# A change to a kernel

A Trainium2 kernel in raw Bass. Each change is traced through the code before it is run; then its result is given, and at the end why.

## The inputs

From the reference program:

~~~python
kernel_name = 'mk_adaln_d2_jaxref_r8_cc6af1'
~~~

The reference program's inputs, by name, type and shape:

~~~text
L0_attn_x: float32 [16, 256, 128]
L0_attn_Wq: float32 [128, 128]
L0_attn_Wk: float32 [128, 64]
L0_attn_Wv: float32 [128, 64]
L0_attn_Wo: float32 [128, 128]
L0_attn_head_scales: float32 [8]
L0_attn_head_dirs: float32 [8, 3]
L0_ffn_ln1_w: float32 [128]
L0_ffn_ln2_w: float32 [128]
L0_ffn_Wq: float32 [128, 128]
L0_ffn_Wk: float32 [128, 32]
L0_ffn_Wv: float32 [128, 32]
L0_ffn_Wo: float32 [128, 128]
L0_ffn_Wr: float32 [128, 8]
L0_ffn_Wg: float32 [8, 128, 256]
L0_ffn_Wu: float32 [8, 128, 256]
L0_ffn_Wd: float32 [8, 256, 128]
L0_c: float32 [16, 128]
L0_wmod: float32 [128, 768]
L1_attn_Wq: float32 [128, 128]
L1_attn_Wk: float32 [128, 128]
L1_attn_Wv: float32 [128, 128]
L1_attn_Wo: float32 [128, 128]
L1_ffn_Wr: float32 [128, 8]
L1_ffn_W1: float32 [8, 128, 512]
L1_ffn_W2: float32 [8, 512, 128]
L1_c: float32 [16, 128]
L1_wmod: float32 [128, 768]
~~~

## The kernel

This version passes the check below. Parts that the changes do not touch are left out, as marked.

~~~python
from contextlib import ExitStack
import numpy as np
import concourse.bass as bass
from concourse import mybir
ALU = mybir.AluOpType
ACT = mybir.ActivationFunctionType
F32 = mybir.dt.float32
F32R = mybir.dt.float32r
BF16 = mybir.dt.bfloat16
I32 = mybir.dt.int32
AX_X = mybir.AxisListType.X
P = 128
D = 128
S = 256
# ... lines 15 to 25 left out
class Attn:
    def __init__(self, index, layer, mod, heads, kv, causal, window, scale):
        self.index = index
# ... lines 29 to 35 left out
        self.scale = scale
# ... lines 37 to 41 left out
        self.first = NB * index
    def q_cols(self):
        return 384 if self.causal else 512
CFGS = [
# ... lines 46 to 49 left out
GROUPS = 4
# ... lines 51 to 67 left out
def select_constants():
    out = np.zeros((P, 3, 4, GROUPS, P), np.float32)
    for c in CFGS:
        for g in range(GROUPS):
# ... lines 72 to 80 left out
def max_place_constant():
    out = np.zeros((P, 2, GROUPS, P), np.float32)
    for c in CFGS[0:2]:
# ... lines 84 to 88 left out
def strip_constants():
    out = np.zeros((P, 2, 1 + 4 * 17), np.float32)
    for c in CFGS[0:2]:
# ... lines 92 to 97 left out
def expert_constants():
    out = np.zeros((P, 6, 8), np.float32)
# ... lines 100 to 103 left out
def adaln_two_layers(nc, a, out):
    with ExitStack() as ctx:
# ... lines 106 to 109 left out
        def sem(name):
            return ctx.enter_context(nc.semaphore(name))
# ... lines 112 to 115 left out
        ps_work = psum("ps_work", [P, 512])
        work = (ps_work[:], ps_four[:, 3, :])
        x_all = sb("x_all", [P, NB * BLK, D])
        res_all = sb("res_all", [P, NB * BLK, D])
        res_words = res_all[:].rearrange("p a d -> p (a d)")
        squares = res_words[:, 0:7 * P].rearrange("p (n m) -> p n m", n=7)
        ident_sb = sb("ident", [P, P])
        ident = ident_sb[:]
        ident_bf = sb("ident_bf", [P, P], BF16)
        masks = sb("masks", [P, 4, P], BF16)
        upper_ones = sb("upper_ones", [P, 2, P], BF16)
        rope = sb("rope", [P, 4, S])
        select = sb("select", [P, 4, GROUPS, P], F32R)
        max_place = sb("max_place", [P, 2, GROUPS, P], F32R)
        strips = sb("strips", [P, 2, 1 + 4 * 17])
        mod_t = sb("mod_t", [P, 2, 2, NB])
        expert_c = sb("expert_c", [P, 6, 8])
        half_neg = sb("half_neg", [P, 2])
        eps = sb("eps", [P, 2])
        one = sb("one", [P, 1])
        ln_w = sb("ln_w", [P, 2])
        silu_c = sb("silu_c", [P, 2, NB])
        c_rows = res_words[0:NB, 7 * P:9 * P].rearrange("p (n m) -> p n m", n=2)
        wmod = sb("wmod", [P, 2, 6 * D])
        wq = sb("wq", [P, 3, 2, D])
        kv_cols = [c.kv * c.hd for c in CFGS]
        wk_all = sb("wk_all", [P, 2 * sum(kv_cols)])
        wv_all = sb("wv_all", [P, sum(kv_cols)])
        wk = [wk_all[:, 2 * sum(kv_cols[:i]):2 * sum(kv_cols[:i + 1])].rearrange("p (t m) -> p t m", t=2)
              for i in range(3)]
        wv = [wv_all[:, sum(kv_cols[:i]):sum(kv_cols[:i + 1])] for i in range(3)]
        wo = sb("wo", [P, 3, D])
        dirs = sb("dirs", [8, 4])
        dir_rows = res_words[0:8, 9 * P:11 * P].rearrange("p (n m) -> p n m", n=2)
        dir_mix = sb("dir_mix", [P, D])
        wr = sb("wr", [P, 2, 8])
        wgu = sb("wgu", [P, 2, E0, F0])
        wg, wu = wgu[:, 0], wgu[:, 1]
# ... lines 154 to 167 left out
        h_t = h_both[:, 1]
# ... lines 169 to 171 left out
        q_st = sb("q_st", [P, RING, GROUPS, S], F32R)
        k_st = sb("k_st", [P, RING, GROUPS, S], F32R)
        v_all = sb("v_all", [P, RING * BLK * 16 * 9])
        v_tok = [v_all[:, 0:RING * BLK * c.kv * (c.hd + 1)].rearrange(
            "p (r k h e) -> p r k h e", r=RING, k=BLK, h=c.kv) for c in CFGS]
        row_max = sb("row_max", [P, 2, 3, 16])
        max_t = sb("max_t", [P, 2, S], F32R)
        attn_f32 = sb("attn_f32", [P, 4, 2, 512])
        probs = attn_f32[:, 0:2].rearrange("p a b c -> p (a b) c")
        o_strips = attn_f32[:, 2]
        recip = sb("recip", [P, 2, BLK * 16])
        o_both = sb("o_both", [P, 2, 2, S])
# ... lines 184 to 190 stand in the diff
        logits = rope_b[:].rearrange("p a s -> p (a s)")[:, 0:NB * BLK * 8].rearrange("p (k e) -> p k e", e=8)
        rt = mod[:].rearrange("p r a d -> p (r a d)").rearrange("p (n k e) -> p n k e", n=6, e=8)
        rt1 = sb("rt1", [P, 12, NB * BLK])
        one_hot = sb("one_hot", [P, NB * BLK, 8], BF16)
        slot_put = sb("slot_put", [P, NB * BLK], I32)
        slot_get = sb("slot_get", [P, NB * BLK], I32)
        weight_t = sb("weight_t", [P, 4, 8])
# ... lines 198 to 203 left out
        w1 = w12[:, 0:2 * F1].rearrange("p (s f) -> p s f", s=2)
        w2 = w12[:, 2 * F1:].rearrange("p (s f d) -> p s f d", s=2, f=F1 // P)
        rows_e = tanh_g.rearrange("p s (k d) -> p s k d", d=D)
        rows_t = gated
        hid_t = wgu[:].rearrange("p a e f -> p (a e f)").rearrange("p (s f t) -> p s f t", s=2, f=F1 // P)
        y_rows = act_t.rearrange("p s (k d) -> p s k d", d=D)
        y_all = attn_f32[:].rearrange("p a b (c d) -> p (a b c) d", d=D)
# ... lines 211 to 222 stand in the diff
        pro_pe = sem("pro_pe")
        pro_act = sem("pro_act")
        x_done = sem("x_done")
        res_done = sem("res_done")
        c_bcast_done = sem("c_bcast_done")
        mod_mm = sem("mod_mm")
        mod_out = sem("mod_out")
# ... lines 230 to 234 left out
        mv_done = sem("mv_done")
        var_done = sem("var_done")
# ... lines 237 to 245 left out
        ht_out = sem("ht_out")
# ... lines 247 to 258 left out
        sel_mm = sem("sel_mm")
# ... lines 260 to 297 left out
        rt_ht_out = sem("rt_ht_out")
# ... lines 299 to 322 left out
        ffn_mm = sem("ffn_mm")
        ffn_out = sem("ffn_out")
        ffn_store = [sem("ffn_store0"), sem("ffn_store1")]
        gathered = sem("gathered")
        y_gated = sem("y_gated")
        final_done = sem("final_done")
# ... lines 329 to 344 stand in the diff
            (wq[:, 2, 0, :], a["L1_attn_WqT"]), (wk[2][:, 0, :], a["L1_attn_WkT"]),
            (wv[2], a["L1_attn_WvT"]), (wo[:, 2, :], a["L1_attn_WoT"]),
            (wr[:, 0, :], a["L0_ffn_Wr"]), (wr[:, 1, :], a["L1_ffn_Wr"]),
            (wg, a["L0_ffn_Wg"].rearrange("e d f -> d e f")),
# ... lines 349 to 355 stand in the diff
        POST = ["combine", "ot", "y"]
        MAXIMA = ["rows", "place0", "place1"]
        BANK = {"mod": 0, "combine": 1, "ot": 0, "ht": 1, "y": 0, "q": 1, "k": 0, "qd": 1, "v": 0,
                "sel0": 1, "sel1": 0, "sel2": 1, "sel3": 0, "rows": 1, "place0": 0, "place1": 1}
        def slots(c, with_post, with_prep, with_next):
            prep = [n for n in PREP if n != "qd" or c.index == 0]
# ... lines 362 to 380 left out
        def at_least(eng, semaphore, value):
            if not isinstance(value, int) or value > 0:
                eng.wait_ge(semaphore, value)
        def n_of(c, b):
            return b + c.first
        def pairs_until(c, b):
            if isinstance(b, int) and b < 0:
# ... lines 388 to 398 left out
        def heads_until(c, b):
            if isinstance(b, int) and b < 0:
                return HEADS_BEFORE[c.index]
            return (b + 1) * c.heads + HEADS_BEFORE[c.index]
        def v_in_work(c):
            return work[BANK["v"]][:, 0:S].rearrange("p (k c) -> p k c", k=BLK)[:, :, 0:c.kv * c.hd].rearrange(
                "p k (h e) -> p k h e", e=c.hd)
        def flags(b):
            if not isinstance(b, int):
# ... lines 408 to 410 left out
        def block_of(x, i):
            return x[:, bass.ds(i, 1), :].rearrange("p o d -> p (o d)")
# ... lines 413 to 418 left out
        def sp_tail(sp):
            def load(e, s):
                at_least(sp, ffn_mm, e - 1)
                at_least(sp, xt_mm, e - 1)
                sp.dma_start(w1[:, s, :], a["L1_ffn_W1"][bass.ds(e, 1), :, :].rearrange("o d f -> d (o f)")
                             ).then_inc(ffn_load[s], 16)
                sp.dma_start(w2[:, s], a["L1_ffn_W2"][bass.ds(e, 1), :, :].rearrange("o (c p) d -> p (o c) d", p=P)
                             ).then_inc(ffn_load[s], 16)
                sp.dma_start(rows_e[:, s].rearrange("p k d -> p (k d)"),
                             slots_dram[bass.ds(e * CAP, CAP), :].rearrange("(p k) d -> p (k d)", p=P)
                             ).then_inc(ffn_load[s], 16)
            def store(e, s):
                sp.wait_ge(ffn_out, e + 1)
                sp.dma_start(y_dram[bass.ds(e * CAP, CAP), :].rearrange("(p k) d -> p (k d)", p=P),
                             y_rows[:, s].rearrange("p k d -> p (k d)")).then_inc(ffn_store[s], 16)
            sp.wait_ge(values_mm, heads_until(CFGS[2], NB - 1))
            sp.wait_ge(scattered, 16 * NB * BLK)
            load(0, 0)
            load(1, 1)
            with sp.Fori(0, E1 // 2 - 1) as g:
# ... lines 439 to 443 left out
            def put(b):
                sp.wait_ge(final_done, b + 1)
                sp.dma_start(OUT[:, bass.ds(b * BLK, BLK), :], x_all[:, bass.ds(b * BLK, BLK), :]
                             ).then_inc(out_store, 16)
            with sp.Fori(0, NB) as b:
                put(b)
            sp.wait_ge(out_store, 16 * NB)
# ... lines 451 to 471 left out
        def pool_moe(pool):
            pool_route(pool, 0)
            def chunk(t, s):
                pool.wait_ge(moe_gated, t + 1)
                xs = x_all[:, bass.ds(t * 4, 4), :]
# ... lines 477 to 480 left out
        def pool_route1(pool):
# ... lines 482 to 485 left out
            for k in range(NB * BLK):
                nc.gpsimd.indirect_dma_start(slots_dram[:], bass.IndirectOffsetOnAxis(ap=slot_put[:, k:k + 1], axis=0),
# ... lines 488 to 490 left out
            for k in range(NB * BLK):
                nc.gpsimd.indirect_dma_start(y_all[:, k, :], None, y_dram[:],
                                             bass.IndirectOffsetOnAxis(ap=slot_get[:, k:k + 1], axis=0)
                                             ).then_inc(gathered, 16)
        def act_prologue(act):
            act.wait_ge(pro_pe, 1)
            nc.scalar.activation(rt[:, 0, 0:2 * NB // 8, :].rearrange("p a b -> p (a b)"), ps_work[:, 0:2 * NB],
                                 ACT.Exp, scale=-1.0).then_inc(pro_act, 1)
        def act_route(act, layer):
            def entry(b, r2):
# ... lines 501 to 505 left out
                if layer == 0 and isinstance(b, int) and b == 0:
                    act.wait_ge(y_out, 2 * NB)
                if layer == 1 and isinstance(b, int) and b == 0:
                    act.wait_ge(y_out, 3 * NB)
                nc.scalar.copy(mod[:, r2].rearrange("p a d -> p (a d)"), ps_work[:, 0:3 * D]).then_inc(rt_mod_out, 1)
                if layer == 0:
                    act.wait_ge(res_done, b + 1)
                    at_least(act, rt_ht_mm, n - 1)
                    for k in range(BLK):
                        last = nc.scalar.activation(hn_tok[:, r2, k, :], block_of(res_all, b * BLK + k),
                                                    ACT.Square, scale=RSQRT_D, accum_out=ssq[:, r2, k:k + 1])
                    last.then_inc(rt_ssq, 1)
# ... lines 518 to 526 stand in the diff
                               ps_out[:, 0:BLK * 8].rearrange("p (k e) -> p k e", e=8)).then_inc(rt_logit, 1)
            entries(act, entry)
            act.wait_ge(rt_diff, layer + 1)
            nc.scalar.activation(rt[:, 1], rt[:, 0], ACT.Exp).then_inc(rt_exp, 1)
        def act_moe(act):
            act_route(act, 0)
            def chunk(t):
                for u in range(2 * E0):
# ... lines 535 to 537 left out
                    nc.scalar.activation(tanh_g[:, u % 2, :], ps_four[:, 2 * (u % 2), :], ACT.Tanh,
                                         scale=0.5).then_inc(tanh_done, 1)
# ... lines 540 to 542 left out
        def act_route1(act):
            act_route(act, 1)
            def expert(e, s):
                act.wait_ge(xt_mm, e + 1)
                at_least(act, up_mm, 4 * e - 4)
                nc.scalar.copy(rows_t[:, s, :], ps_work[:]).then_inc(xt_out, 1)
                for f in range(F1 // P):
                    act.wait_ge(up_mm, 4 * e + f + 1)
                    at_least(act, ffn_mm, e - 1)
                    nc.scalar.activation(hid_t[:, s, f, :], ps_four[:, f, :], ACT.Relu
                                         ).then_inc(relu_done, 1)
            for e in range(2):
                expert(e, e)
            with act.Fori(0, E1 // 2 - 1) as g:
                for s in range(2):
# ... lines 558 to 564 stand in the diff
                                    dirs[:, 0:3].unsqueeze(1).to_broadcast([8, 8, 3]), ALU.mult).then_inc(pro_dve, 1)
            dve.wait_ge(pro_dve, 2)
            nc.vector.tensor_scalar(dir_rows[:, 1, :], dir_rows[:, 0, :], dirs[:, 3:4], None,
                                    ALU.mult).then_inc(pro_dve, 1)
            dve.wait_ge(pro_act, 1)
            e = rt[:, 0, 0:2 * NB // 8, :].rearrange("p a b -> p (a b)")
            nc.vector.tensor_scalar(e, e, 1.0, None, ALU.add).then_inc(pro_dve, 1)
            dve.wait_ge(pro_dve, 4)
            nc.vector.reciprocal(e, e).then_inc(pro_dve, 1)
            dve.wait_ge(pro_dve, 5)
            nc.vector.tensor_tensor(silu_c[:].rearrange("p l b -> p (l b)"), ps_work[:, 0:2 * NB], e,
                                    ALU.mult).then_inc(pro_dve, 1)
            dve.wait_ge(pro_dve, 6)
            dve.wait_ge(pro_pe, 2)
            nc.vector.scalar_tensor_tensor(dir_mix[:], ident, 0.25, ps_work[:, P:2 * P], ALU.mult,
                                           ALU.add).then_inc(pro_dve, 1)
            dve.wait_ge(pro_pe, 3)
# ... lines 582 to 588 stand in the diff
                n = layer * NB + b
                if layer == 1:
                    dve.wait_ge(x_done, NB + b + 1)
                    for k in range(BLK):
                        last = nc.vector.bn_stats(stats6[:, r2, k, :], block_of(x_all, b * BLK + k))
                    last.then_inc(rt_stats, 1)
                    dve.wait_ge(rt_stats, b + 1)
                    at_least(dve, rt_mod_mm, n - 1)
                    if isinstance(b, int) and b < 2:
                        dve.wait_ge(mod_mm, (3 if layer else 2) * NB)
                    nc.vector.tensor_copy(c_bcast[:, r2, :], silu_c[:, layer, bass.ds(b, 1)].to_broadcast([P, P])
# ... lines 600 to 603 left out
                else:
                    at_least(dve, rt_mod_mm, n - 1)
                    if isinstance(b, int) and b < 2:
                        dve.wait_ge(mod_mm, (3 if layer else 2) * NB)
                    nc.vector.tensor_copy(c_bcast[:, r2, :], silu_c[:, layer, bass.ds(b, 1)].to_broadcast([P, P])
# ... lines 609 to 624 left out
                else:
                    for k in range(BLK):
                        last = nc.vector.tensor_scalar(hn_tok[:, r2, k, :], block_of(x_all, b * BLK + k),
# ... lines 628 to 644 left out
            index_down = expert_c[:, 0:1, :].to_broadcast(shape)
# ... lines 646 to 674 left out
            src, dst = 3, 4
            shift = 1
            while shift < n:
                link(nc.vector.tensor_copy(rt[:, dst, 0:shift], rt[:, src, 0:shift]))
                link(nc.vector.tensor_tensor(rt[:, dst, shift:], rt[:, src, shift:], rt[:, src, 0:n - shift], ALU.add))
                src, dst = dst, src
                shift *= 2
            link(nc.vector.tensor_tensor(rt[:, src], rt[:, src], counts, ALU.subtract))
            link(nc.vector.tensor_tensor(rt[:, src], rt[:, src], earlier, ALU.add))
            link(nc.vector.tensor_tensor(rt[:, src], rt[:, src], rt[:, 2], ALU.mult))
            link(nc.vector.tensor_reduce(rt1[:, 6, :], rt[:, src], AX_X, ALU.add))
            link(nc.vector.tensor_tensor(rt[:, 5], rt[:, 2], expert_c[:, 1:2, :].to_broadcast(shape), ALU.mult))
            link(nc.vector.tensor_reduce(rt1[:, 7, :], rt[:, 5], AX_X, ALU.add))
            token = expert_c[:, 2:6, :].rearrange("p a b -> p (a b)")
# ... lines 689 to 695 left out
        def dve_moe(dve):
            dve_route(dve, 0)
            def chunk(t, s):
# ... lines 699 to 724 left out
                nc.vector.tensor_copy(weight_t[:], rt[:, 2, bass.ds(t * 4, 4), :]).then_inc(weight_done, 1)
# ... lines 726 to 733 left out
                nc.vector.tensor_tensor(moe_y[:, s], acc[:], res_all[:, bass.ds(t * 4, 4), :], ALU.add
# ... lines 735 to 739 left out
                for k in range(2):
                    ins = nc.vector.tensor_tensor(moe_y[:, s, 2 * k:2 * k + 2, :], moe_y[:, s, 2 * k:2 * k + 2, :],
                                                  gates_all[:, bass.ds(t * 2 + k, 1), :].to_broadcast([P, BLK, D]),
# ... lines 743 to 749 left out
        def dve_route1(dve):
            dve_route(dve, 1)
            def expert(e, s):
                dve.wait_ge(ffn_mm, e + 1)
                if not isinstance(e, int) or e >= 2:
# ... lines 755 to 762 left out
            for b in range(NB):
                for k in range(BLK):
                    j = b * BLK + k
                    last = nc.vector.scalar_tensor_tensor(y_all[:, j, :], y_all[:, j, :], rt1[:, 3, j:j + 1],
                                                          gates_all[:, b, :], ALU.mult, ALU.mult)
                last.then_inc(y_gated, 1)
                dve.wait_ge(y_gated, b + 1)
# ... lines 770 to 776 stand in the diff
            last.then_inc(pro_pe, 1)
            pe.wait_ge(pro_dve, 6)
            nc.tensor.matmul(ps_work[:, P:2 * P], dir_rows[:, 0, :], dir_rows[:, 1, :], start=True, stop=True
                             ).then_inc(pro_pe, 1)
            pe.wait_ge(pro_dve, 7)
            for layer in range(2):
                for k in range(2):
                    last = nc.tensor.matmul(ps_work[:, (2 * layer + k) * NB:(2 * layer + k + 1) * NB],
                                            wmod[:, layer, k * D:(k + 1) * D], silu_c[:, layer, :],
# ... lines 786 to 793 stand in the diff
                n = layer * NB + b
                pe.wait_ge(rt_bcast, n + 1)
                if isinstance(b, int) and b == 0:
                    pe.wait_ge(y_out, (3 if layer else 2) * NB)
                at_least(pe, rt_ht_out, n)
                nc.tensor.matmul(ps_work[:, 0:3 * D], c_bcast[:, r2, :], wmod[:, layer, 3 * D:6 * D],
                                 start=True, stop=True).then_inc(rt_mod_mm, 1)
# ... lines 801 to 805 left out
                for k in range(BLK):
                    src = hn_tok[:, r2, k, :] if layer == 0 else h_tok[:, r2, k, :]
                    last = nc.tensor.transpose(ps_work[:, k * P:(k + 1) * P], src, ident)
                last.then_inc(rt_ht_mm, 1)
                pe.wait_ge(rt_ht_out, n + 1)
                at_least(pe, rt_logit, n)
                if isinstance(b, int) and b == 0:
                    pe.wait_ge(o_done, (3 if layer else 2) * NB)
                for k in range(BLK):
                    lhs = h_t[:, r2, k * P:(k + 1) * P]
                    last = nc.tensor.matmul(ps_out[:, k * 8:(k + 1) * 8], lhs, wr[:, layer, :], start=True, stop=True)
# ... lines 817 to 823 stand in the diff
                def up(u):
                    n = t * 2 * E0 + u
                    e, f = u // 2, u % 2
                    at_least(pe, act_done, n - 1)
                    for i, w in enumerate((wg, wu)):
                        last = nc.tensor.matmul(ps_four[:, 2 * f + i, :], w[:, e, f * P:(f + 1) * P], x_t,
# ... lines 830 to 850 left out
        def pe_route1(pe):
            pe_route(pe, 1)
            pe.wait_ge(rt_onehot, 1)
            pe.wait_ge(max_done, HEADS_BEFORE[2] + NB * CFGS[2].heads)
            hot = one_hot[:].rearrange("p k e -> p (k e)")
            n = NB * BLK * 8
            nc.tensor.matmul(ps_max[:, 0, 0:n], upper_ones[:, 0, :], hot, start=True, stop=True)
            nc.tensor.matmul(ps_max[:, 1, 0:n], upper_ones[:, 1, :], hot, start=True, stop=True).then_inc(rt_rank_mm, 1)
            def expert(e, s):
                pe.wait_ge(ffn_load[s], 24 * (e - s) + 48)
                at_least(pe, xt_out, e)
                for k in range(4):
                    last = nc.tensor.transpose(ps_work[:, k * P:(k + 1) * P], rows_e[:, s, k, :], ident)
# ... lines 864 to 875 left out
                last.then_inc(ffn_mm, 1)
            pe.wait_ge(routed, 1)
            for e in range(2):
                expert(e, e)
            with pe.Fori(0, E1 // 2 - 1) as g:
                for s in range(2):
# ... lines 882 to 902 stand in the diff
            sp_tail(sp)
        @block.gpsimd
        def _(pool):
            def ones_column(c):
                if c.index > 0:
                    pool.wait_ge(values_mm, HEADS_BEFORE[c.index])
                v = v_all[:, 0:RING * BLK * c.kv * (c.hd + 1)].rearrange("p (n e) -> p n e", e=c.hd + 1)
                nc.gpsimd.memset(v[:, :, c.hd:c.hd + 1], 1.0).then_inc(ones_ready, 1)
            nc.gpsimd.memset(zeros, 0.0).then_inc(zeros_ready, 1)
            nc.gpsimd.memset(half_neg[:], -0.5)
            nc.gpsimd.memset(eps[:], LN_EPS)
# ... lines 914 to 928 stand in the diff
                    dst = w[:, 1, :].rearrange("p (h e) -> p h e", e=c.hd)
                    if c.layer == 0:
                        nc.gpsimd.tensor_copy(dst[:, :, 0:half], src[:, :, half:])
                        last = nc.gpsimd.tensor_copy(dst[:, :, half:], src[:, :, 0:half])
# ... lines 933 to 950 stand in the diff
                    pool.wait_ge(mv_done, n + 1)
                    nc.gpsimd.tensor_tensor(var_eps[:, r2, :], mean_var[:, r2, :, 1], eps[:], ALU.add
                                            ).then_inc(var_done, 1)
                    pool.wait_ge(var_done, n + 1)
                    nc.gpsimd.tensor_tensor(rstd[:, r2, :], var_eps[:, r2, :], half_neg[:],
                                            ALU.pow).then_inc(rstd_done, 1)
# ... lines 957 to 971 left out
                if name in ("q", "k"):
# ... lines 973 to 976 left out
                    if c.index > 0 or i == 1:
                        at_least(pool, sel_mm, 4 * n)
# ... lines 979 to 988 left out
            def post(c, b, r, name):
                if name == "y" and c.index != 1:
                    pool.wait_ge(y_out, n_of(c, b) + 1)
                    xs = x_all[:, bass.ds(b * BLK, BLK), :]
                    nc.gpsimd.tensor_tensor(xs, xs, y_tok[:, r % 2], ALU.add).then_inc(x_done, 1)
            def maxima(c, b, r, name):
# ... lines 995 to 1005 stand in the diff
            def finish(c):
                post(c, NB - 1, (NB - 1) % RING, "y")
            run(pool, CFGS[0], start, segment, finish)
            run(pool, CFGS[1], start, segment, finish)
            pool_moe(pool)
            run(pool, CFGS[2], start, segment, finish)
            pool_route1(pool)
# ... lines 1013 to 1018 stand in the diff
                    act.wait_ge(mod_mm, n + 1)
                    at_least(act, y_out, n - RING + 1)
                    if c.index == 1:
                        nc.scalar.copy(mod[:, r].rearrange("p a d -> p (a d)"), work[BANK[name]][:, 0:3 * D]
                                       ).then_inc(mod_out, 1)
                        act.wait_ge(h_done, n - NB + 1)
                    else:
                        nc.scalar.copy(mod[:, r, 2, :], work[BANK[name]][:, 0:D]).then_inc(mod_out, 1)
                    if c.index == 1:
                        at_least(act, ht_mm, n - 1)
                        for k in range(BLK):
                            last = nc.scalar.activation(hn_tok[:, r2, k, :], h_tok[:, r, k, :], ACT.Square, scale=RSQRT_D,
                                                        accum_out=ssq[:, r2, k:k + 1])
                        last.then_inc(ssq_done, 1)
                if name == "ht":
# ... lines 1034 to 1040 stand in the diff
                                             scale=mod_t[:, c.layer, 1, bass.ds(b, 1)]).then_inc(ht_out, 1)
                if name == "qd":
                    act.wait_ge(qd_mm, n + 1)
                    at_least(act, sel_mm, 4 * n)
                    nc.scalar.copy(split[:, 0, 0, :], work[BANK[name]][:, 0:S]).then_inc(q_hi, 1)
                if name == "v":
                    act.wait_ge(v_mm, n + 1)
                    at_least(act, values_mm, heads_until(c, b - RING))
                    nc.scalar.copy(v_tok[c.index][:, r, :, :, 0:c.hd], v_in_work(c)).then_inc(v_out, 1)
                if name[:3] == "sel":
                    j = int(name[3])
                    act.wait_ge(sel_mm, 4 * n + j + 1)
                    if j % 2 == 0:
                        at_least(act, values_mm, heads_until(c, b - RING))
                    dst = (q_st, k_st)[j // 2][:, r, 2 * (j % 2):2 * (j % 2) + 2, :]
                    src = work[BANK[name]].rearrange("p (g s) -> p g s", g=2)
                    if j < 2:
                        nc.scalar.copy(dst, src).then_inc(sel_out, 1)
                    else:
                        nc.scalar.activation(dst, src, ACT.Identity, bias=strips[:, c.kind, 0:1]
                                             ).then_inc(sel_out, 1)
            def post(c, b, r, name):
                n, r2 = n_of(c, b), r % 2
                if name == "ot":
                    act.wait_ge(ot_mm, n + 1)
                    at_least(act, y_mm, n)
                    nc.scalar.copy(o_t[:, r2, :], work[BANK[name]][:, 0:S]).then_inc(ot_out, 1)
            def maxima(c, b, r, name):
                n, r2 = n_of(c, b), r % 2
                if name != "rows":
                    return
                act.wait_ge(mt_mm, n + 1)
# ... lines 1073 to 1080 stand in the diff
                        if name != "qd" or c.index == 0:
                            prep(c, b, b, name)
                maxima(c, 0, 0, "rows")
            def pair_out(c, b, p):
                base = 32 * (p % 4)
                act.wait_ge(values_mm, HEADS_BEFORE[c.index] + b * c.heads + 2 * p + 2)
                if p == 0:
                    at_least(act, combined, n_of(c, b))
                nc.scalar.copy(o_strips[base:base + c.hd + 1, p // 4, :], ps_out[0:c.hd + 1, :]
                               ).then_inc(strips_out, 1)
            def segment(c, b, r):
                w = c.q_cols()
                for h, (_, before, behind) in enumerate(slots(c, *flags(b))):
# ... lines 1094 to 1097 left out
                    nc.scalar.activation(probs[:, h % 4, 0:w], ps_exp[:, h % 3, 0:w], ACT.Exp, scale=c.scale
# ... lines 1099 to 1107 left out
            run(act, CFGS[0], start, segment, finish)
            run(act, CFGS[1], start, segment, finish)
            act_moe(act)
            run(act, CFGS[2], start, segment, finish)
            act_route1(act)
        @block.vector
        def _(dve):
            dve_prologue(dve)
            def prep(c, b, r, name):
# ... lines 1117 to 1123 stand in the diff
                        dve.wait_ge(moe_done, NB // 2)
                    for k in range(BLK):
                        last = nc.vector.bn_stats(stats6[:, r2, k, :], block_of(x_all, b * BLK + k))
                    last.then_inc(stats_done, 1)
                    dve.wait_ge(stats_done, n + 1)
                    at_least(dve, mod_mm, n - 1)
                    nc.vector.tensor_copy(c_bcast[:, r2, :], silu_c[:, c.layer, bass.ds(b, 1)].to_broadcast([P, P])
# ... lines 1131 to 1143 left out
                    for k in range(BLK):
                        last = nc.vector.tensor_scalar(h_tok[:, r, k, :], block_of(x_all, b * BLK + k),
# ... lines 1146 to 1160 left out
                if name in ("q", "k"):
# ... lines 1162 to 1167 left out
                    nc.vector.tensor_tensor(rope_a[0:m, i, :], work[BANK[name]][0:m, 0:S], rope[0:m, t, :], ALU.mult)
                    nc.vector.tensor_tensor(rope_b[0:m, i, :], work[BANK[name]][0:m, S:2 * S], rope[0:m, t + 1, :],
                                            ALU.mult).then_inc(rope_done, 1)
                if name == "qd":
                    dve.wait_ge(q_hi, n + 1)
                    nc.vector.tensor_tensor(split[:, 0, 1, :], work[BANK[name]][:, 0:S], split[:, 0, 0, :].bitcast(F32),
                                            ALU.subtract).then_inc(q_lo, 1)
            def post(c, b, r, name):
                n, r2 = n_of(c, b), r % 2
                if name == "combine":
# ... lines 1178 to 1180 left out
                    po = work[BANK[name]][:, 0:rows * (c.hd + 1)].rearrange("p (h e) -> p h e", e=c.hd + 1)
# ... lines 1182 to 1187 left out
                if name == "y":
                    dve.wait_ge(y_mm, n + 1)
                    y = work[BANK[name]][:, 0:S].rearrange("p (k d) -> p k d", k=BLK)
                    if c.index != 1:
                        if isinstance(b, int):
# ... lines 1193 to 1195 left out
                    else:
                        nc.vector.tensor_tensor(y_tok[:, r2], y, h_tok[:, r], ALU.add).then_inc(y_out, 1)
                        dve.wait_ge(y_out, n + 1)
                        nc.vector.tensor_scalar(res_all[:, bass.ds(b * BLK, BLK), :], y_tok[:, r2], CLIP, -CLIP,
                                                ALU.min, ALU.max).then_inc(res_done, 1)
            def head_max(c, b, r, h):
# ... lines 1202 to 1207 left out
                src = ps_max[:, h % 2, 0:c.q_cols()].rearrange("p (k s) -> p k s", k=parts)
                nc.vector.tensor_reduce(row_max[:, r2, 0:parts, h], src, AX_X, ALU.max).then_inc(max_done, 1)
# ... lines 1210 to 1213 left out
            def maxima(c, b, r, name):
                n, r2 = n_of(c, b), r % 2
                if name == "rows":
                    dve.wait_ge(mt_hi, n + 1)
                    nc.vector.tensor_tensor(max_t[32:32 + c.heads, r2, :], work[BANK[name]][0:c.heads, 0:S],
                                            max_t[0:c.heads, r2, :].bitcast(F32), ALU.subtract).then_inc(mt_out, 1)
                else:
# ... lines 1221 to 1223 left out
                    nc.vector.tensor_tensor(half, half.bitcast(F32), work[BANK[name]].rearrange("p (g s) -> p g s", g=2),
# ... lines 1225 to 1243 left out
            run(dve, CFGS[0], start, segment, finish)
            run(dve, CFGS[1], start, segment, finish)
            dve_moe(dve)
            run(dve, CFGS[2], start, segment, finish)
            dve_route1(dve)
        @block.tensor
        def _(pe):
            pe_prologue(pe)
            def prep(c, b, r, name, free):
                n, r2 = n_of(c, b), r % 2
                m = c.kv * c.hd
                bank = work[BANK[name]]
                at_least(pe, *free)
                if name == "mod":
                    pe.wait_ge(c_bcast_done, n + 1)
                    first, w = (0, 3 * D) if c.index == 1 else (2 * D, D)
                    nc.tensor.matmul(bank[:, 0:w], c_bcast[:, r2, :],
                                     wmod[:, c.layer, c.mod + first:c.mod + first + w],
                                     start=True, stop=True).then_inc(mod_mm, 1)
                if name == "ht":
                    if c.index == 1:
                        pe.wait_ge(hn_done, n - NB + 1)
                        src = hn_tok[:, r2]
                    else:
                        pe.wait_ge(xhat_done, n + 1)
                        src = h_tok[:, r]
                    for k in range(BLK):
                        last = nc.tensor.transpose(bank[:, k * P:(k + 1) * P], src[:, k, :], ident)
                    last.then_inc(ht_mm, 1)
                if name == "q":
                    pe.wait_ge(ht_out, n + 1)
                    for i in range(2):
                        last = nc.tensor.matmul(bank[:, i * S:(i + 1) * S], wq[:, c.index, i, :], h_t[:, r2, :],
                                                start=True, stop=True)
                    last.then_inc(q_mm, 1)
                if name == "k":
                    for i in range(2):
                        last = nc.tensor.matmul(bank[0:m, i * S:(i + 1) * S], wk[c.index][:, i, :],
                                                h_t[:, r2, :], start=True, stop=True)
# ... lines 1283 to 1287 left out
                if name == "v":
                    for k in range(BLK):
                        last = nc.tensor.matmul(bank[:, k * P:k * P + m], h_t[:, r2, k * P:(k + 1) * P],
                                                wv[c.index], start=True, stop=True)
                    last.then_inc(v_mm, 1)
                if name[:3] == "sel":
# ... lines 1294 to 1297 left out
                    for g in range(2):
                        for part in range(2):
                            last = nc.tensor.matmul(bank[:, g * S:(g + 1) * S],
                                                    select[0:rows, 2 * i + part, 2 * (j % 2) + g, :],
                                                    split[0:rows, i, part, :], start=(part == 0), stop=(part == 1))
                    last.then_inc(sel_mm, 1)
            def post(c, b, r, name, free):
                n, r2 = n_of(c, b), r % 2
                bank = work[BANK[name]]
                pe.wait_ge(*free)
                if name == "combine":
# ... lines 1309 to 1312 left out
                    for k in range(BLK):
                        for g in range(c.pairs // 4):
                            for i in range(2):
                                at = i * S + k * P
                                last = nc.tensor.matmul(columns[:, k, g, i], o_strips[:, g, at:at + P],
                                                        strips[:, c.kind, 1:1 + w], start=True, stop=True)
                    last.then_inc(combined, 1)
                if name == "ot":
                    pe.wait_ge(o_done, n + 1)
                    for k in range(BLK):
                        last = nc.tensor.transpose(bank[:, k * P:(k + 1) * P], o_tok[:, r2, k, :], ident)
# ... lines 1324 to 1356 left out
            def exp_scores(c, b, r, h):
# ... lines 1358 to 1365 left out
                elif isinstance(b, int) and b == 0:
# ... lines 1367 to 1385 left out
            def values(c, b, r, h):
# ... lines 1387 to 1393 left out
                for kb in range(BLK):
                    first = P if c.causal and kb == 1 else 0
                    last = nc.tensor.matmul(ps_out[0:c.hd + 1, (h % 2) * S + first:(h % 2 + 1) * S],
                                            v_tok[c.index][:, r, kb, kv, :],
                                            probs[:, h % 4, kb * S:kb * S + S - first],
                                            start=(kb == 0), stop=(kb == 1), skip_group_check=True)
                last.then_inc(values_mm, 1)
            def maxima(c, b, r, name, free):
                n, r2 = n_of(c, b), r % 2
                bank = work[BANK[name]]
                pe.wait_ge(*free)
                if name == "rows":
# ... lines 1406 to 1409 left out
                    for k in range(BLK):
                        last = nc.tensor.transpose(bank[0:c.heads, k * P:(k + 1) * P],
                                                   row_max[:, r2, k, 0:c.heads], ident)
                    last.then_inc(mt_mm, 1)
                else:
                    j = int(name[5])
                    pe.wait_ge(mt_out, n + 1)
                    for g in range(2):
                        last = nc.tensor.matmul(bank[:, g * S:(g + 1) * S], max_place[:, c.kind, 2 * j + g, :],
                                                max_t[:, r2, :], start=True, stop=True)
                    last.then_inc(place_mm, 1)
            readers = {"mod": (mod_out, 1, 1), "ht": (ht_out, 1, 1), "q": (q_rope, 1, 1), "k": (k_rope, 1, 1),
# ... lines 1422 to 1431 left out
            def tracked(free):
                def step(f):
                    def g(c, b, r, name):
                        f(c, b, r, name, free[BANK[name]])
                        free[BANK[name]] = reader_of(c, b, name)
                    return g
                return step(post), step(prep), step(maxima)
# ... lines 1439 to 1446 stand in the diff
                            prep_step(c, b, b, name)
                for h in range(c.heads):
                    max_scores(c, 0, 0, h)
                for name in MAXIMA:
                    maxima_step(c, 0, 0, name)
            def segment(c, b, r):
                n = n_of(c, b)
# ... lines 1454 to 1471 left out
            run(pe, CFGS[0], start, segment, finish)
            run(pe, CFGS[1], start, segment, finish)
            pe_moe(pe)
            run(pe, CFGS[2], start, segment, finish)
            pe_route1(pe)
_SHAPES = {"squares": square_constants, "rope": rope_tables, "experts": expert_constants,
           "select": select_constants, "max_place": max_place_constant, "strips": strip_constants}
_INS = ["L0_attn_x", "L0_attn_Wq", "L0_attn_Wk", "L0_attn_Wv", "L0_attn_Wo", "L0_attn_head_scales",
        "L0_attn_head_dirs", "L0_ffn_ln1_w", "L0_ffn_ln2_w", "L0_ffn_Wq", "L0_ffn_Wk", "L0_ffn_Wv", "L0_ffn_Wo",
        "L0_ffn_Wr", "L0_ffn_Wg", "L0_ffn_Wu", "L0_ffn_Wd", "L0_c", "L0_wmod", "L1_ffn_Wr", "L1_ffn_W1", "L1_ffn_W2",
        "L1_c", "L1_wmod"]
# ... lines 1483 to 1498 left out
~~~

## The check

Each version is built for the chip and then run in the instruction-level simulator with its race detector on. The run must end, and the outputs must be finite and agree with the reference within bounds. A version can fail by a data race, a semaphore race, a deadlock, NaN or inf, wrong values, a read of memory that it has not written, or a refusal by the build. The simulator fills memory that was never written with NaN and refuses most reads of bytes that still belong to an earlier tile.

## Change 1, to the kernel above

~~~diff
--- before.py
+++ after.py
@@ -184,7 +184,7 @@
         o_tok = o_both[:, 0].rearrange("p a (k d) -> p a k d", d=D)
         o_t = o_both[:, 1]
         y_tok = sb("y_tok", [P, 2, BLK, D])
-        zeros = attn_f32[:, 0, 0, :]
+        zeros = attn_f32[:, 3, 0, :]
         ht_all = attn_f32[:].rearrange("p a b c -> p (a b c)")
         gates_all = sb("gates_all", [P, NB, D])
         stage = gates_all[:].rearrange("p b d -> p (b d)")
@@ -211,12 +211,13 @@
         slots_dram = nc.dram_tensor("slots_dram", [2 * TOKENS, D], F32, kind="Internal").ap()
         y_dram = nc.dram_tensor("y_dram", [TOKENS, D], F32, kind="Internal").ap()
         loads = sem("loads")
+        loads_late = sem("loads_late")
+        x_first = sem("x_first")
         x_load = sem("x_load")
         sel_load = sem("sel_load")
         select_ready = sem("select_ready")
         zeros_ready = sem("zeros_ready")
         ones_ready = sem("ones_ready")
-        folded = sem("folded")
         rotated = sem("rotated")
         zero_store = sem("zero_store")
         pro_dve = sem("pro_dve")
@@ -329,16 +330,19 @@
         out_store = sem("out_store")
         X = a["L0_attn_x"].rearrange("b (k p) d -> p (b k) d", p=P)
         OUT = out.rearrange("b (k p) d -> p (b k) d", p=P)
-        dma_list = [
-            (squares, a["squares"]), (ident, a["squares"][:, 0, :]), (rope[:], a["rope"]), (expert_c[:], a["experts"]),
-            (strips[:], a["strips"]),
-            (c_rows[:, 0, :], a["L0_c"]), (c_rows[:, 1, :], a["L1_c"]),
+        place_stage = res_words[:, 11 * P:11 * P + 2 * GROUPS * P]
+        first_loads = [
+            (ident, a["squares"][:, 0, :]), (c_rows[:, 0, :], a["L0_c"]), (c_rows[:, 1, :], a["L1_c"]),
+            (dirs[:, 0:3], a["L0_attn_head_dirs"]),
+            (dirs[:, 3:4], a["L0_attn_head_scales"].rearrange("(h o) -> h o", o=1)),
             (wmod[:, 0, :], a["L0_wmod"]), (wmod[:, 1, :], a["L1_wmod"]),
             (wq[:, 0, 0, :], a["L0_attn_Wq"]), (wk[0][:, 0, :], a["L0_attn_Wk"]),
             (wv[0], a["L0_attn_Wv"]), (wo[:, 0, :], a["L0_attn_Wo"]),
-            (dirs[:, 0:3], a["L0_attn_head_dirs"]),
-            (dirs[:, 3:4], a["L0_attn_head_scales"].rearrange("(h o) -> h o", o=1)),
-            (wq[:, 1, 0, :], a["L0_ffn_Wq"]), (wk[1][:, 0, :], a["L0_ffn_Wk"]),
+            (rope[:], a["rope"]), (strips[:], a["strips"]), (squares, a["squares"]),
+            (place_stage, a["max_place"].rearrange("p k g m -> p (k g m)")),
+        ]
+        late_loads = [
+            (expert_c[:], a["experts"]), (wq[:, 1, 0, :], a["L0_ffn_Wq"]), (wk[1][:, 0, :], a["L0_ffn_Wk"]),
             (wv[1], a["L0_ffn_Wv"]), (wo[:, 1, :], a["L0_ffn_Wo"]),
             (ln_w[:, 0:1], a["L0_ffn_ln1_w"].rearrange("(h o) -> h o", o=1)),
             (ln_w[:, 1:2], a["L0_ffn_ln2_w"].rearrange("(h o) -> h o", o=1)),
@@ -349,7 +353,6 @@
             (wu, a["L0_ffn_Wu"].rearrange("e d f -> d e f")),
             (wd[:], a["L0_ffn_Wd"].rearrange("e (c p) d -> p e c d", p=P)),
         ]
-        N_LOADS = len(dma_list)
         def n_of(c, b):
             return b + c.first
         PREP = ["mod", "ht", "q", "k", "qd", "v", "sel0", "sel1", "sel2", "sel3"]
@@ -518,9 +521,12 @@
                 act.wait_ge(rt_ht_mm, n + 1)
                 at_least(act, rt_logit_mm, n - 1)
                 if layer == 0:
-                    nc.scalar.copy(ht_all[:, bass.ds(b * S, S)], ps_work[:, 0:S])
-                nc.scalar.copy(h_t[:, r2, :], ps_work[:, 0:S]).then_inc(rt_ht_out, 1)
+                    nc.scalar.activation(ht_all[:, bass.ds(b * S, S)], ps_work[:, 0:S], ACT.Identity,
+                                         scale=ln_w[:, 1:2])
+                    nc.scalar.activation(h_t[:, r2, :], ps_work[:, 0:S], ACT.Identity, scale=ln_w[:, 1:2]
+                                         ).then_inc(rt_ht_out, 1)
                 if layer == 1:
+                    nc.scalar.copy(h_t[:, r2, :], ps_work[:, 0:S]).then_inc(rt_ht_out, 1)
                     nc.scalar.copy(res_all[:, bass.ds(b * BLK, BLK), :], h_tok[:, r2]).then_inc(rt_kept, 1)
                 act.wait_ge(rt_logit_mm, n + 1)
                 nc.scalar.copy(logits[:, bass.ds(b * BLK, BLK), :],
@@ -558,7 +564,7 @@
                     expert(g * 2 + (2 + s), s)
         def dve_prologue(dve):
             nc.vector.memset(dir_rows[:], 0.0).then_inc(pro_dve, 1)
-            dve.wait_ge(loads, 16 * N_LOADS)
+            dve.wait_ge(loads, 16 * len(first_loads))
             dve.wait_ge(pro_dve, 1)
             nc.vector.tensor_tensor(dir_rows[:, 0, :].rearrange("p (h e) -> p h e", e=16)[:, :, 0:3],
                                     ident[0:8, 0:8].unsqueeze(2).to_broadcast([8, 8, 3]),
@@ -582,7 +588,8 @@
             both = ps_work[:, 0:4 * NB].rearrange("p (l k b) -> p l k b", l=2, k=2)
             nc.vector.tensor_copy(mod_t[:, :, 0, :], both[:, :, 0, :])
             nc.vector.tensor_scalar(mod_t[:, :, 1, :], both[:, :, 1, :], 1.0, None, ALU.add).then_inc(pro_dve, 1)
-            nc.vector.memset(o_strips, 0.0).then_inc(pro_dve, 1)
+            nc.vector.memset(o_strips, 0.0)
+            nc.vector.tensor_copy(max_place[:].rearrange("p k g m -> p (k g m)"), place_stage).then_inc(pro_dve, 1)
         chain = [0]
         def dve_route(dve, layer):
             def entry(b, r2):
@@ -770,7 +777,7 @@
                 xs = x_all[:, b * BLK:(b + 1) * BLK, :]
                 nc.vector.tensor_tensor(xs, xs, y_all[:, b * BLK:(b + 1) * BLK, :], ALU.add).then_inc(final_done, 1)
         def pe_prologue(pe):
-            pe.wait_ge(loads, 16 * N_LOADS)
+            pe.wait_ge(loads, 16 * len(first_loads))
             for layer in range(2):
                 last = nc.tensor.transpose(ps_work[:, layer * NB:(layer + 1) * NB], c_rows[:, layer, :],
                                            ident[0:NB, 0:NB])
@@ -786,8 +793,6 @@
                                             start=True, stop=True)
             last.then_inc(pro_pe, 1)
             pe.wait_ge(pro_dve, 9)
-            pe.wait_ge(rotated, 1)
-            pe.wait_ge(select_ready, 1)
             pe.wait_ge(ones_ready, 2)
         def pe_route(pe, layer):
             def entry(b, r2):
@@ -817,7 +822,6 @@
                 last.then_inc(rt_logit_mm, 1)
             entries(pe, entry)
         def pe_moe(pe):
-            pe.wait_ge(folded, 2)
             pe_route(pe, 0)
             def chunk(t):
                 x_t = ht_all[:, bass.ds(t * 512, 512)]
@@ -882,21 +886,25 @@
                     expert(g * 2 + (2 + s), s)
         @block.sync
         def _(sp):
-            for dst, src in dma_list:
-                sp.dma_start(dst, src).then_inc(loads, 16)
             stage_sel = stage.rearrange("p (a b) -> p a b", a=4)
             sel_dram = a["select"].rearrange("p a b g m -> p a b (g m)")
-            sp.dma_start(stage[:, 0:2 * GROUPS * P], a["max_place"].rearrange("p k g m -> p (k g m)")
-                         ).then_inc(sel_load, 16)
             k = NB * BLK // 8
-            for n in range(8):
+            for dst, src in first_loads[0:5]:
+                sp.dma_start(dst, src).then_inc(loads, 16)
+            sp.dma_start(x_all[:, 0:k, :], X[:, 0:k, :]).then_inc(x_first, 16)
+            for dst, src in first_loads[5:]:
+                sp.dma_start(dst, src).then_inc(loads, 16)
+            sp.dma_start(stage_sel, sel_dram[:, 0]).then_inc(sel_load, 16)
+            for n in range(1, 8):
                 sp.dma_start(x_all[:, n * k:(n + 1) * k, :], X[:, n * k:(n + 1) * k, :]).then_inc(x_load, 16)
+            for dst, src in late_loads:
+                sp.dma_start(dst, src).then_inc(loads_late, 16)
             sp.wait_ge(zeros_ready, 1)
             for n in range(8):
                 sp.dma_start(slots_dram[n * CAP:(n + 1) * CAP, :].rearrange("(p k) d -> p (k d)", p=P),
                              zeros).then_inc(zero_store, 16)
-            for n in range(3):
-                sp.wait_ge(select_ready, n + 1)
+            for n in range(1, 3):
+                sp.wait_ge(select_ready, n)
                 if n == 2:
                     sp.wait_ge(moe_done, NB // 2)
                 sp.dma_start(stage_sel, sel_dram[:, n]).then_inc(sel_load, 16)
@@ -914,15 +922,10 @@
             nc.gpsimd.memset(one[:], 1.0)
             ones_column(CFGS[0])
             nc.gpsimd.memset(max_t[:].bitcast(F32), 0.0).then_inc(ones_ready, 1)
-            pool.wait_ge(loads, 16 * N_LOADS)
+            pool.wait_ge(loads, 16 * len(first_loads))
             nc.gpsimd.tensor_copy(ident_bf[:], squares[:, 0, :])
             nc.gpsimd.tensor_copy(masks[:], squares[:, 1:5, :])
-            nc.gpsimd.tensor_copy(upper_ones[:], squares[:, 5:7, :])
-            nc.gpsimd.tensor_scalar(wq[:, 1, 0, :], wq[:, 1, 0, :], ln_w[:, 0:1], None, ALU.mult)
-            nc.gpsimd.tensor_scalar(wk[1][:, 0, :], wk[1][:, 0, :], ln_w[:, 0:1], None, ALU.mult)
-            nc.gpsimd.tensor_scalar(wv[1], wv[1], ln_w[:, 0:1], None, ALU.mult).then_inc(folded, 1)
-            pool.wait_ge(folded, 1)
-            for c in CFGS:
+            def rotate(c):
                 for w in (wq[:, c.index], wk[c.index]):
                     half = c.hd // 2
                     src = w[:, 0, :].rearrange("p (h e) -> p h e", e=c.hd)
@@ -933,18 +936,8 @@
                     else:
                         nc.gpsimd.tensor_copy(dst[:, :, 0:half], src[:, :, 1::2])
                         last = nc.gpsimd.tensor_copy(dst[:, :, half:], src[:, :, 0::2])
-            last.then_inc(rotated, 1)
-            pool.wait_ge(sel_load, 16)
-            nc.gpsimd.tensor_copy(max_place[:].rearrange("p k g m -> p (k g m)"), stage[:, 0:2 * GROUPS * P]
-                                  ).then_inc(select_ready, 1)
-            def load_select(c):
-                at_least(pool, sel_mm, 4 * c.first)
-                pool.wait_ge(sel_load, 16 * (c.index + 2))
-                nc.gpsimd.tensor_copy(select[:].rearrange("p b g m -> p (b g m)"), stage).then_inc(select_ready, 1)
-            load_select(CFGS[0])
-            nc.gpsimd.tensor_scalar(wr[:, 0, :], wr[:, 0, :], ln_w[:, 1:2], None, ALU.mult)
-            nc.gpsimd.tensor_scalar(wg, wg, ln_w[:, 1:2], None, ALU.mult)
-            nc.gpsimd.tensor_scalar(wu, wu, ln_w[:, 1:2], None, ALU.mult).then_inc(folded, 1)
+                last.then_inc(rotated, 1)
+            rotate(CFGS[0])
             def prep(c, b, r, name):
                 n, r2 = n_of(c, b), r % 2
                 if name == "mod":
@@ -995,11 +988,15 @@
                 pass
             def start(c):
                 if c.index > 0:
-                    load_select(c)
                     ones_column(c)
                 for b in (0, 1):
                     for name in PREP:
                         prep(c, b, b, name)
+                if c.index == 0:
+                    pool.wait_ge(loads_late, 16 * len(late_loads))
+                    nc.gpsimd.tensor_copy(upper_ones[:], squares[:, 5:7, :]).then_inc(ones_ready, 1)
+                    rotate(CFGS[1])
+                    rotate(CFGS[2])
             def segment(c, b, r):
                 for _, before, behind in slots(c, *flags(b)):
                     walk(c, b, r, post, prep, maxima, before + behind)
@@ -1013,6 +1010,10 @@
         @block.scalar
         def _(act):
             act_prologue(act)
+            def load_select(c):
+                at_least(act, sel_mm, 4 * c.first)
+                act.wait_ge(sel_load, 16 * (c.index + 1))
+                nc.scalar.copy(select[:].rearrange("p b g m -> p (b g m)"), stage).then_inc(select_ready, 1)
             def prep(c, b, r, name):
                 n, r2 = n_of(c, b), r % 2
                 if name == "mod":
@@ -1034,7 +1035,8 @@
                     act.wait_ge(ht_mm, n + 1)
                     at_least(act, v_mm, n - 1)
                     if c.index == 1:
-                        nc.scalar.copy(h_t[:, r2, :], work[BANK[name]][:, 0:S]).then_inc(ht_out, 1)
+                        nc.scalar.activation(h_t[:, r2, :], work[BANK[name]][:, 0:S], ACT.Identity,
+                                             scale=ln_w[:, 0:1]).then_inc(ht_out, 1)
                     else:
                         nc.scalar.activation(h_t[:, r2, :], work[BANK[name]][:, 0:S], ACT.Identity,
                                              bias=mod_t[:, c.layer, 0, bass.ds(b, 1)],
@@ -1073,8 +1075,10 @@
                 at_least(act, place_mm, 2 * n - 2)
                 nc.scalar.copy(max_t[0:c.heads, r2, :], work[BANK[name]][0:c.heads, 0:S]).then_inc(mt_hi, 1)
             def start(c):
+                load_select(c)
                 if c.index == 0:
                     act.wait_ge(ones_ready, 2)
+                else:
                     act.wait_ge(zero_store, 16 * 8)
                 for b in (0, 1):
                     for name in PREP:
@@ -1117,7 +1121,10 @@
                 n, r2 = n_of(c, b), r % 2
                 if name == "mod":
                     if c.index == 0:
-                        dve.wait_ge(x_load, 16 * 8)
+                        if isinstance(b, int) and b < 2:
+                            dve.wait_ge(x_first, 16)
+                        else:
+                            dve.wait_ge(x_load, 16 * 7)
                     elif c.index == 1:
                         dve.wait_ge(x_done, b + 1)
                     else:
@@ -1439,8 +1446,11 @@
             def start(c):
                 first = (rt_ht_out, NB) if c.index == 2 else (y_out, c.first)
                 post_step, prep_step, maxima_step = tracked({0: first, 1: (o_done, c.first)})
+                pe.wait_ge(rotated, c.index + 1)
+                pe.wait_ge(select_ready, c.index + 1)
                 if c.index > 0:
-                    pe.wait_ge(ones_ready, c.index + 2)
+                    pe.wait_ge(loads_late, 16 * len(late_loads))
+                    pe.wait_ge(ones_ready, c.index + 3)
                 for b in (0, 1):
                     for name in PREP:
                         if name != "qd" or c.index == 0:
~~~

### Trace

1. Hunks in order.
- `zeros` moves from `attn_f32[:, 0, 0, :]` to `attn_f32[:, 3, 0, :]`.
- `loads_late` and `x_first` are added and `folded` is removed.
- `dma_list` splits into `first_loads` and `late_loads`. `place_stage` is laid in `res_words`.
- `act_route` and the CFG 1 `ht` step scale by `ln_w`.
- The DVE and PE prologues wait for the first loads. DVE now copies `max_place`.
- The PE prologue drops `rotated` and `select_ready`; `pe_moe` drops `folded`.
- SP is reordered.
- Pool loses the folding, the `max_place` copy and `load_select`, gains `rotate(c)`, and copies `upper_ones` later.
- ACT gains `load_select`, and its `zero_store` wait moves.
- The first DVE wait on `x_all` splits. PE `start` gains waits.

2. Sizes. `stage` is `gates_all`, NB*128 words, and holds 4*512 = 2048 words, so NB is at least 16. With NB = 16, `res_words` has 4096 words. `squares` takes 0:896, `c_rows` 896:1152, `dir_rows` 1152:1408 and `place_stage` 1408:2432. These are disjoint and in bounds. DVE's early memset of `dir_rows`, before any load wait, touches none of the DMA destinations. One added semaphore net is small; the total cannot be formed.

3. `zeros`. Pool writes `attn_f32[:, 3, 0, :]` and SP reads it after `zeros_ready`. In CFG 0, ACT writes `probs` (indices 0 and 1) and `o_strips` (index 2), never index 3 in printed lines. DVE's memset covers index 2 only. `ht_all` covers index 3, but ACT writes it in `act_moe`, after its own `start` of CFG 1 executed `act.wait_ge(zero_store, 16 * 8)`. Eight stores give 128, so that is the full count. `y_all` and the scatters come later still. Ordered.

4. `x_all`. k = 32/8 = 4 columns, which is blocks 0 and 1 at BLK = 2. DVE waits `x_first` 16 for b = 0 and 1, and for every later or register b waits `x_load` 112, which is seven DMAs. Could a register b below 2 occur? Either way the `else` branch would wait only for `x_load`, and `x_first` was already waited by the same queue in `start`. Pool's `xs` update follows `y_out` from DVE, and it touches blocks that have landed. The last x DMA is n = 7, columns 28:32.

5. `max_place`. DVE waits `16 * len(first_loads)`, which includes the `place_stage` load, then copies into the F32R tile. `pro_dve` counts: memset 1, direction products 2 and 3, add 4, reciprocal 5, silu 6, `dir_mix` 7, `mod_t` 8, and the new copy 9. PE waits 9. The `o_strips` memset lost its own increment, but it precedes the copy on the same strict-FIFO VectorE queue and the copy carries the increment. Does a datum need more than that? The first writer after it is ACT's `pair_out`, far behind PE's `values_mm`, so it is closed by `pe.wait_ge(pro_dve, 9)`.

6. `select`, traced by values. SP loads part 0 into `stage`: `sel_load` 16. ACT `start` of CFG 0 waits 16 and copies: `select_ready` 1. PE waits 1. SP n = 1 waits `select_ready` 1 and loads: 32. ACT in CFG 1 waits `sel_mm` 64 and `sel_load` 32: `select_ready` 2. SP n = 2 waits 2 and `moe_done` 8, then loads: 48. ACT in CFG 2 waits 48: `select_ready` 3. PE waits 3. Could a hidden PE wait still demand the old `c.index + 2`? The old ordering was already carried without one: in CFG 0 by pool's split work issued after the copy, later by `ones_ready` index + 2 issued after `load_select`. Nothing printed demands a 4. The old pool copy is gone, and PE's own wait replaces the implied order.

7. Deadlock through step 6. ACT reaches its CFG 2 wait only after `act_moe`. The `moe_done` work needs DVE and pool, whose MoE inputs come from ACT and PE instructions already issued. In CFG 0, SP issues the part-0 load before any semaphore wait. SP's late loads also precede its first wait. No cycle appears.

8. Pool `rotated`. `rotate(CFGS[0])` gives 1 after the first loads. `ident_bf` and `masks` precede it on pool. After its two prep blocks pool waits `loads_late`, copies `upper_ones`, and gives 2 and 3. Do those prep blocks need anything behind them? They need DVE `mv_done` and `rope_done`, and in the second block PE `sel_mm` 4; before its own prep steps PE `start` of CFG 0 needs only `rotated` 1 and `select_ready` 1. They advance. PE in CFG 1 and CFG 2 waits 2 and 3.

9. `ones_ready`: column 0 gives 1, `max_t` 2, `upper_ones` 3, column 1 gives 4, column 2 gives 5. PE waits index + 3, so 4 and 5. ACT waits 2 in CFG 0. The increments all come from one engine in issue order. `upper_ones` reads `squares`, in `res_all`; DVE first writes the `squares` part of `res_all` in CFG 1 after `y_mm`, behind PE's wait for 4. This closes the overwrite.

10. `late_loads` readers. `wq`, `wk`, `wv`, `wo`, `wr`, `wg`, `wu` and `wd` are read by PE after `pe.wait_ge(loads_late, ...)` in CFG 1's `start`. Pool waits itself before rotating. `expert_c` is read by DVE after routing products from PE. `ln_w` is read by ACT with no wait of its own. Is that a race? ACT first executes `act.wait_ge(ht_mm, n + 1)`, and PE issued that transpose after its `loads_late` wait. The route use goes through `rt_ht_mm` the same way.

11. Arithmetic. The old code multiplied weight rows, indexed by input channel on partitions, by `ln_w`. Now `h_t` rows on the same partitions are multiplied: the same product. All of q, k and v for CFG 1 were folded, and all read `h_t`. For the MoE, `wr` layer 0 reads `h_t`, and `wg` and `wu` read `ht_all`; both are scaled. Layer 1 keeps a plain copy. `rt_ht_out` increments once per block in both layers. The Trainium skill's ScalarE page allows a per-partition [128,1] scale on PSUM input, so the operand is legal.

12. `gates_all` against `stage`. ACT reads part 1 before `select_ready` 2, and PE's CFG 1 work follows. Routing writes gates later, and the part-2 load waits for `moe_done`. The lines that write gates are left out.

13. Weighing. No printed line leaves an access unordered. The riskiest new access is ACT's read of `ln_w`, closed by `ht_mm` behind PE's `loads_late` wait; next is the `upper_ones` copy, closed by `ones_ready` 4. The remaining doubt is in left-out lines that might use a removed name or an old count. The forecast is a pass.

Verdict before the run: it passes the check (chance of passing: 85 in 100).

### Result

The version failed with a data race.

~~~text
RaceCondition: Single-core race (core 0)
READ(eps) without proper synchronization with prior op WRITE(eps) which is Pool instruction #7, but this READ is only synchronized with Pool instructions through #4.
Prior Instruction I-207 :  PL Memset out=[dt.float32@eps_set:[[2, 128], [1, 2]]] mode=Const constant=925353388 
Current Instruction I-219 :  PL TensorTensor wait:S[mv_done]>=1 out=[dt.float32@var_eps_set:[[4, 128], [1, 2]]] in=[dt.float32@mean_var_set+1:[[8, 128], [2, 2]], dt.float32@eps_set:[[2, 128], [1, 2]]] op=AluOpType.add  update:S[var_done]++1
~~~

## Trying a fix

Pool's add `var_eps = mean_var + eps` (I-219) waits only for `mv_done` >= 1, yet reads `eps`, which Pool's memset I-207, its instruction #7, wrote. The wait vouches for Pool only through #4. DVE reaches `mv_done` from loads, PE and ACT, with no wait on Pool's setup; PE's `ones_ready` wait comes after its last `pro_pe` increment. Before the change, Pool's own `pool.wait_ge(folded, 1)` followed the memsets and ordered them; the change deleted it with the folding. Issue order alone is no completion. A repair has to make Pool wait for a completion after the memset. `rotated` 1, incremented at the end of `rotate(CFGS[0])`, covers `eps`, `half_neg`, `one`, `max_t` and the copies together, so one wait before `prep` serves every later Pool use.

~~~diff
--- before.py
+++ after.py
@@ -939,4 +939,5 @@
                 last.then_inc(rotated, 1)
             rotate(CFGS[0])
+            pool.wait_ge(rotated, 1)
             def prep(c, b, r, name):
                 n, r2 = n_of(c, b), r % 2
~~~

The wait follows the increment it needs on the same queue, and that work needs only the first loads, so it cannot deadlock. Completion of the last rotation copy covers the earlier `eps` and `half_neg` memsets. No count changes: `rotated` still reaches 2 and 3 later, after the wait. The remaining risk is a second lost order elsewhere in this large reordering, perhaps in left-out lines, since the run stopped early in the first block. A pass is likely. Chance of passing: 80 in 100.

The patched version passed the check.

The run confirms that one Pool wait on `rotated` closes the reported race and that no further fault shows under the check; the patched version was not run on a chip. The patch adds a real completion wait. It also holds Pool's first `prep` work until the first rotation copies have completed; a wait for `ones_ready` 2 would have covered `eps` more narrowly. No hunk of the change was tested alone.

## Why change 1 failed

Where no drain lies between, the checker wants a semaphore path from a Pool write to a later Pool read; program order is not one. That program order is not one comes from the message, for this pair. Before the change the path was `pool.wait_ge(folded, 1)`, met by the third folding `tensor_scalar`. The later `half_neg` read was never exposed, because it sits behind `pool.wait_ge(var_done, n + 1)`, a wait on Pool's own add.

A chip would probably not be harmed (not run). Writer and reader both cover all 128 partitions of `eps` from partition 0, so each Q7 core reads only what it wrote. The Trainium skill's GPSIMD page describes the stale read for partitions that a different core wrote, and says a core starts the next instruction after finishing its share. On this pair the checker is stricter.

The trace in hindsight. Step 1 lists "Pool loses the folding" and "`pe_moe` drops `folded`", but no step lists Pool's own deleted `pool.wait_ge(folded, 1)` or asks which Pool writes it covered. Step 8 follows `rotated` and the first prep blocks only for progress: "They advance." It does not ask what orders Pool's reads of Pool's own earlier results. The unsignalled memset, the printed add that reads `eps[:]`, and the absence of any Pool wait on a Pool increment between them pointed to the fault before the run. Part of DVE's `mod` step is left out, so the message, not the printed lines, settles that `mv_done` carries no Pool completion as late as the memset.

Step 13's "No printed line leaves an access unordered" is therefore false under the checker. Step 6 also explains the old CFG 0 ordering by "pool's split work issued after the copy", which the printed lines do not establish. They show Pool issuing `load_select(CFGS[0])` before its `prep` work, but neither Pool's split writes nor PE's wait for them. The only `select_ready` wait they show on the old PE is the prologue's wait for 1, the `max_place` copy.

To carry over. When an edit deletes an engine's wait on its own semaphore, list the earlier reads and writes on that engine that the wait covered, signalled or not, and check that a path of waits, direct or through another engine, or an explicit drain, still orders each later access that conflicts with them. For Pool this checker demands such a path or an explicit drain even where the skill page's different-core hazard does not arise.
